# A change to a kernel

A Trainium2 kernel in raw Bass. Each change is traced through the code before it is run; then its result is given, and at the end why.

## The inputs

From the reference program:

~~~python
kernel_name = 'mk_recurrent_d2_jaxref_r8_53f242'
~~~

The reference program's inputs, by name, type and shape:

~~~text
L0_attn_x: float32 [8, 512, 128]
L0_attn_Wq: float32 [2, 128, 128]
L0_attn_Wk: float32 [128, 128]
L0_attn_Wv: float32 [128, 128]
L0_attn_Wo: float32 [128, 256]
L0_ffn_router_w: float32 [8, 128]
L0_ffn_w1_w: float32 [8, 512, 128]
L0_ffn_w1_b: float32 [8, 512]
L0_ffn_w2_w: float32 [8, 128, 512]
L0_ffn_w2_b: float32 [8, 128]
L0_ffn_wg_w: float32 [8, 512, 128]
L0_ffn_wg_b: float32 [8, 512]
L1_attn_conv_w: float32 [128, 7]
L1_attn_norm1_w: float32 [128]
L1_attn_norm2_w: float32 [128]
L1_attn_Wdecay: float32 [128, 128]
L1_attn_bdecay: float32 [128]
L1_attn_Wgate: float32 [128, 128]
L1_attn_bgate: float32 [128]
L1_attn_state_scale: float32 []
L1_attn_Wk: float32 [128, 32]
L1_attn_M: float32 [32, 32]
L1_attn_Wmem: float32 [32, 128]
L1_attn_mem_scale: float32 []
L1_attn_Wc: float32 [384, 128]
L1_attn_bc: float32 [128]
L1_attn_Wup: float32 [128, 512]
L1_attn_Wg: float32 [128, 512]
L1_attn_Wdown: float32 [512, 128]
L1_ffn_weight: float32 [128, 128]
L1_ffn_aux_weight1: float32 [128, 128]
L1_ffn_aux_weight2: float32 [128, 128]
L1_ffn_bias: float32 [128]
~~~

## The kernel

This version passes the check below. Parts that the changes do not touch are left out, as marked.

~~~python
from contextlib import ExitStack
import numpy as np
import concourse.bass as bass
from concourse import mybir
F32 = mybir.dt.float32
BF16 = mybir.dt.bfloat16
U32 = mybir.dt.uint32
I32 = mybir.dt.int32
ALU = mybir.AluOpType
ACT = mybir.ActivationFunctionType
AX = mybir.AxisListType
P = 128
NSEQ, SEQ = 8, 512
TPS = SEQ // P
NT = NSEQ * TPS
E, F = 8, 512
FC = F // P
TAPS = 7
PAD = TAPS - 1
SLOT_TILES = 2 * NT + E - 1
SLOTS = SLOT_TILES * P
ROW = P + 2
FILL = 9
# ... lines 24 to 27 left out
STEPS = [(3, 0), (0, 0), (3, 1), (0, 1), (2, 0), (1, 0), (2, 1), (1, 1)]
# ... lines 29 to 33 left out
SCAT_BURST = 4
# ... lines 35 to 37 left out
    return (SLOT_TILES + 1 - u) // 2
# ... lines 39 to 44 stand in the diff
C_PAD = C_TAG + 4 * NT
C_EXN = C_PAD + FILL
C_ALL = C_EXN + E
BELOW = -3.0e38
ULP_IS_P = P * 2.0 ** 23
V_N1, V_N2, V_BDEC, V_BGATE, V_BC, V_BF, V_CONV, V_ALL = 0, 1, 2, 3, 4, 5, 6, 6 + TAPS
def build(nc, t, out):
    ctx = ExitStack()
    with ctx:
        def sb(name, shape, dt=F32):
            return ctx.enter_context(nc.sbuf_tensor(name, shape, dt))
        def sem(name):
            return ctx.enter_context(nc.semaphore(name))
        X = sb("X", [P, NT, P])
        XR = sb("XR", [P, NT, ROW])
        XN = XR[:, :, 0:P]
        XNT = sb("XNT", [P, NT * P])
        SA = sb("SA", [P, NT, P])
        WGE = sb("WGE", [P, E, F])
        WB = WGE[:, 0:WBUFS, :]
        WU = WGE[:, WBUFS:WBUFS + 2, :]
        W1E = sb("W1E", [P, E, F])
        W2E = sb("W2E", [P, E, FC, P])
        SPARE = sb("SPARE", [P, E, F])
# ... lines 69 to 71 left out
        CST = sb("CST", [P, C_ALL])
        VEC = sb("VEC", [P, V_ALL])
        WQK = sb("WQK", [P, 3, P])
        ROUT = sb("ROUT", [P, E])
        VO = sb("VO", [P, 3, P])
        CVO = sb("CVO", [P, 2, P])
        YO = [sb(f"YO{u}", [P, P]) for u in range(2)]
        ROPE = sb("ROPE", [P, 4, SEQ])
# ... lines 80 to 84 left out
        WDN = sb("WDN", [P, FC, P])
# ... lines 86 to 94 left out
        ONB = sb("ONB", [P, P], BF16)
        HALF = sb("HALF", [P, NT])
        MEAN = sb("MEAN", [P, 1])
# ... lines 98 to 104 left out
        SLOT = sb("SLOT", [P, 2, NT], U32)
# ... lines 106 to 111 left out
            def take(self, *shape):
                n = int(np.prod(shape))
                v = self.over[:, self.at:self.at + n]
                self.at += n
                assert self.at <= self.size, self.at
                if len(shape) == 2:
                    v = v.rearrange("p (a b) -> p a b", a=shape[0])
                if len(shape) == 3:
                    v = v.rearrange("p (a b c) -> p a b c", a=shape[0], b=shape[1])
                return v
# ... lines 122 to 127 stand in the diff
        IXF = r.take(2, NT)
        SH = r.take(NT, E)
        SUME = r.take(NT)
# ... lines 131 to 136 stand in the diff
        SUMT = r.take(E)
        REM = r.take(E)
        TCN = r.take(E)
        CTL = r.take(E)
        POS = r.take(NT, E)
        PIC = r.take(2, NT * E)
        SLF = r.take(2, NT)
        CM2 = r1.take(SLOT_TILES, E)
        TEF = r1.take(SLOT_TILES)
        ONES = r1.take(E)
        ZERO = r1.take(FILL, ROW)
        WQS = r1.take(3, P)
# ... lines 149 to 152 left out
        rb = Region()
        QT, U = [None, None], [None, None]
        for u in (NB % 2, 1 - NB % 2):
            if u != NB % 2:
# ... lines 157 to 164 stand in the diff
        NM = rb.take(NS)
        DEN = rb.take(NS)
        RD = rb.take(NS)
        rc = Region()
        rc.at = kept_in_c
        XT = [rc.take(P) for _ in range(2)]
        ZB = [rc.take(FC, P) for _ in range(2)]
        HT = [rc.take(FC, P) for _ in range(2)]
        free = [w[:, e, :] for w in (WGE, SPARE) for e in range(E)]
        def take():
            return free.pop(0)
# ... lines 176 to 180 left out
        SQR = take()
        H2 = take()
        G1 = take()
        OF = take()
        LOC = take()
# ... lines 186 to 193 left out
        SSE, RS = (small[:, (16 + n) * TPS:(17 + n) * TPS] for n in range(2))
# ... lines 195 to 205 left out
        UU = W1E[:, 0:FC, :]
        SIL = W1E[:, FC:FC + 2, :]
        HP1 = W2E[:].rearrange("p e c d -> p (e c d)")[:, 0:PAD + SEQ]
        CUM = W2E[:].rearrange("p e c d -> p (e c d)")[:, 2 * SEQ:3 * SEQ + 1]
        MIXL = W2E[:].rearrange("p e c d -> p (e c d)")[:, 4 * SEQ:5 * SEQ]
        Y0 = XR[:].rearrange("p n d -> p (n d)")[:, 0:NT * P].rearrange("p (n d) -> p n d", d=P)
        Y1 = XNT[:].rearrange("p (n d) -> p n d", d=P)
        B = [ctx.enter_context(nc.psum_tensor(f"bank{i}", [P, 512], F32)) for i in range(8)]
        slots_x = nc.dram_tensor("slots_x", [SLOTS, ROW], F32, kind="Internal").ap()
        rows_y = nc.dram_tensor("rows_y", [2 * TOKENS + FILL * P, P], F32, kind="Internal").ap()
        ident = CST[:, C_ID:C_ID + P]
# ... lines 217 to 223 stand in the diff
        ld_l1 = sem("ld_l1")
        dve_own = sem("dve_own")
# ... lines 226 to 231 stand in the diff
        a_ve = sem("a_ve")
        a_xn = sem("a_xn")
# ... lines 234 to 239 stand in the diff
        r_exp = sem("r_exp")
        r_m = sem("r_m")
        r_cnt = sem("r_cnt")
        r_cnt_out = sem("r_cnt_out")
# ... lines 244 to 247 left out
        r_slot = sem("r_slot")
# ... lines 249 to 253 left out
        proj_full = sem("proj_full")
        proj_free = sem("proj_free")
        qk_done = sem("qk_done")
# ... lines 257 to 261 left out
        pt_done = sem("pt_done")
# ... lines 263 to 275 left out
        c_ht = sem("c_ht")
# ... lines 277 to 291 stand in the diff
        d_f1, d_fg, d_g, d_u, d_sil, d_uu, d_dn, d_s, d_of, d_ot, d_out, d_st = (
# ... lines 293 to 309 left out
        def locals_done(b):
# ... lines 311 to 316 stand in the diff
        def roots_bank(b):
# ... lines 318 to 328 stand in the diff
        slots_x_b = slots_x.rearrange("(n r) d -> r n d", r=BLK)
        rows_y_t = rows_y[0:2 * TOKENS, :].rearrange("(k n p) d -> p k n d", k=2, p=P)
# ... lines 331 to 340 stand in the diff
            sp.dma_start(MWK[:, 0:32], t["m"]).then_inc(ld_l1, 16)
# ... lines 342 to 344 left out
            for n in range(8):
                first, end = FILL * n, min(FILL * (n + 1), SLOT_TILES)
                sp.dma_start(slots_x[first * P:end * P, :].rearrange("(p j) d -> p j d", p=P),
                             ZERO[:, 0:end - first, :]).then_inc(zero_out, 16)
# ... lines 349 to 360 left out
                load_expert(n - PACE, n - PACE)
            for e in range(E):
                sp.wait_ge(proj_full, PACE + WBUFS + e)
                sp.dma_start(SPARE[:, e, :], t["wgu"][:, e, F:2 * F]).then_inc(ld_moe, 16)
            for e in range(E):
                sp.wait_ge(proj_full, PACE + WBUFS + E + e // 2)
                sp.dma_start(W2E[:, e, :, :], t["w2"][:, e, :, :]).then_inc(ld_moe, 16)
            sp.wait_ge(proj_full, 4 * NB)
# ... lines 369 to 398 left out
                sp.wait_ge(c_st[u], 16 * stores(u))
# ... lines 400 to 406 stand in the diff
            for half in range(2):
                sp.wait_ge(d_out, NSEQ + half)
                sp.dma_start(out_r[:, half_tiles(half), :], X[:, half_tiles(half), :]).then_inc(d_st, 16)
            sp.wait_ge(d_st, 16 * (NSEQ + 1))
        @block.gpsimd
        def _(pool):
            pool.memset(ONB[:], 1.0).then_inc(one_set, 1)
# ... lines 414 to 432 stand in the diff
            pool.wait_ge(r_exp, 1)
            pool.wait_ge(r_gate0, 1)
            pool.tensor_tensor(GATE[1], DIF, GATE[0], ALU.mult).then_inc(r_gate1, 1)
# ... lines 436 to 438 left out
            pool.wait_ge(r_slot, 1)
            out_rows = [0]
            def send_rows(k, group):
                for n in range(group * SCAT_BURST, (group + 1) * SCAT_BURST):
                    pool.indirect_dma_start(
                        out=slots_x, out_offset=bass.IndirectOffsetOnAxis(ap=SLOT[:, k, n:n + 1], axis=0),
# ... lines 445 to 448 left out
            def second_tags(group):
                tiles = slice(group * SCAT_BURST, (group + 1) * SCAT_BURST)
                pool.tensor_copy(XR[:, tiles, P:], TAG[:, 1, tiles, :]).then_inc(tagged, 1)
# ... lines 452 to 462 stand in the diff
                pool.wait_ge(tagged, group + 3)
                send_rows(1, group + 1)
                landed()
            pool.wait_ge(scat, 16 * 2 * NT)
            pool.wait_ge(w_c3, 1)
            pool.wait_ge(w_am, TAPS - KEPT)
            pool.tensor_tensor(TAPW[:, PAD - KEPT, :], TAPW[:, PAD - KEPT, :], CHN[:, 0, :], ALU.add).then_inc(w_ready, 1)
            def rows_of(first, end, part):
                pool.wait_ge(tags_ld, 16 * part)
                pool.tensor_copy(DST[:, first:end], TAGS[:, first:end, 0]).then_inc(dst_set, 1)
# ... lines 473 to 483 left out
            def front(b):
                tiles = slice(b * TPS, (b + 1) * TPS)
                pool.wait_ge(d_g0, b + 1)
                pool.tensor_tensor(Y0[:, tiles, :], Y0[:, tiles, :], SA[:, tiles, :], ALU.mult).then_inc(d_sg, 1)
            def add_x(b):
                tiles = slice(b * TPS, (b + 1) * TPS)
# ... lines 490 to 513 left out
            def rms(b):
                pool.wait_ge(d_sse, b + 1)
# ... lines 516 to 522 stand in the diff
            pool.memset(ZERO1, 0.0).then_inc(d_zero, 1)
            pool.memset(HIGH, DECAY_HI).then_inc(d_zero, 1)
            pool.wait_ge(d_mo, 1)
            both(1)
            pool.wait_ge(d_x1, 1)
# ... lines 528 to 555 left out
        def _(pe):
            pe.wait_ge(one_set, 1)
            def keep_warm(bank, times):
                for _ in range(times):
# ... lines 560 to 566 stand in the diff
                    n = b * TPS + i
                    mm = pe.matmul(B[6][:, n * E:(n + 1) * E], XNT[:, n * P:(n + 1) * P], ROUT[:],
                                   start=True, stop=True)
                mm.then_inc(a_lg, 1)
            def transposes(b):
# ... lines 572 to 575 left out
                for i in range(TPS):
                    mm = pe.transpose(B[4 + b % 2][:, i * P:(i + 1) * P], XN[:, b * TPS + i, :], ident)
                mm.then_inc(a_tr, 1)
            def value_output():
                pe.wait_ge(ld_attn, 16 * N_ATTN)
                for h in range(2):
                    mm = pe.matmul(B[7][:, h * P:(h + 1) * P], VO[:, 0, :], VO[:, 1 + h, :], start=True, stop=True)
                mm.then_inc(vo_done, 1)
            def project(b, u, part):
# ... lines 585 to 599 stand in the diff
                            pe.wait_ge(proj_free, 4 * b + 3)
                        mm = pe.matmul(B[i // 2][:, (i % 2) * 2 * P:(i % 2 + 1) * 2 * P], xt[:, i * P:(i + 1) * P],
                                       CVO[:].rearrange("p h d -> p (h d)"), start=True, stop=True)
                mm.then_inc(proj_full, 1)
            def scores(b, u, k):
                i, h = STEPS[k]
                if k == 0:
                    pe.wait_ge(qk_done, 3 * b + 3)
# ... lines 608 to 610 left out
                bank = B[2 + k % 2]
                pe.matmul(bank[:, 0:(i + 1) * P], QT[u][h][:, i * P:(i + 1) * P], QT[u][2][:, 0:(i + 1) * P],
                          start=True, stop=False)
                pe.matmul(bank[:, i * P:(i + 1) * P], identb, maskb, start=False, stop=True).then_inc(s_full, 1)
            def turn(b, k):
# ... lines 616 to 625 stand in the diff
                for j in range(i + 1):
                    mm = pe.transpose(B[4 + k % 2][:, j * P:(j + 1) * P], PR[k % 2][:, j * P:(j + 1) * P], ident)
                mm.then_inc(t_done, 1)
            def weigh(b, u, k):
                i, h = STEPS[k]
                n = NS * b + k
                pe.wait_ge(pt_done, n + 1)
# ... lines 633 to 639 stand in the diff
# ... lines 640 to 643 left out
                for j in range(i + 1):
                    mm = pe.matmul(reg, PT[k % 2][:, j * P:(j + 1) * P], U[u][:, j, h * P:(h + 1) * P],
                                   start=(j == 0), stop=(j == i))
# ... lines 647 to 662 stand in the diff
                    if not (first and k < 1):
                        turn(b if k >= 1 else b - 1, (k - 1) % NS)
                    if not (first and k < 2):
# ... lines 666 to 670 left out
            def composite(step):
                if step == 0:
                    pe.wait_ge(ld_l1, 16 * N_L1)
# ... lines 674 to 682 left out
                if step == 2:
                    pe.wait_ge(w_c2, 1)
                    pe.wait_ge(w_gf, 1)
                    pe.matmul(B[7][:, 2 * P:3 * P], MWK[:, 32:], CHN[0:32, 1, :], start=True, stop=True
                              ).then_inc(w_t3, 1)
            for b in range(NSEQ):
# ... lines 689 to 714 stand in the diff
# ... lines 715 to 717 left out
            def c_gate(j, u, q):
# ... lines 719 to 722 left out
                for c in range(FC):
                    mm = pe.matmul(B[1 + u][:, c * P:(c + 1) * P], WB[:, q, c * P:(c + 1) * P], XT[u],
                                   start=True, stop=True)
                mm.then_inc(c_g, 1)
            def c_up(j, u, q):
# ... lines 728 to 730 left out
                for c in range(FC):
                    mm = pe.matmul(B[3 + u][:, c * P:(c + 1) * P], WU[:, u, c * P:(c + 1) * P], XT[u],
                                   start=True, stop=True)
                mm.then_inc(c_h, 1)
            def c_down(j, u, e):
# ... lines 736 to 738 left out
                for c in range(FC):
                    mm = pe.matmul(B[5 + u][:, 0:P], HT[u][:, c, :], W2E[:, bass.ds(e, 1), c, :], start=(c == 0),
# ... lines 741 to 937 left out
        def _(dve):
            own = [0]
            def link(ins):
                own[0] += 1
# ... lines 942 to 956 stand in the diff
                dve.wait_ge(a_rstd, b + 1)
                dve.scalar_tensor_tensor(out=NMR[:, tiles], in0=MV[:, tiles, 0], scalar=-1.0, in1=RSTD[:, tiles],
# ... lines 959 to 1018 stand in the diff
                dve.reciprocal(GATE[0], SUME).then_inc(r_gate0, 1)
            def experts(part):
                if part == 0:
                    link(dve.tensor_tensor(CM2, CTL[:, None, :].broadcast_to([P, SLOT_TILES, E]),
                                           CST[:, C_TILE:C_TILE + SLOT_TILES, None].broadcast_to([P, SLOT_TILES, E]),
                                           ALU.is_le))
                if part == 1:
                    link(dve.tensor_reduce(TEF, CM2, AX.X, ALU.add))
                if part == 2:
                    dve.tensor_scalar(TEXP[:], TEF, float(E - 1), None, ALU.min).then_inc(r_texp, 1)
            def rope(b, u, part):
                rope_begin(b, part)
# ... lines 1031 to 1056 stand in the diff
                dve.wait_ge(pv_done, NS * b + (k + 1))
# ... lines 1058 to 1060 left out
                dve.scalar_tensor_tensor(out=SA[:, bass.ds(b * TPS + i, 1), :].rearrange("p a d -> p (a d)"), in0=reg,
                                         scalar=RD[:, k:k + 1], in1=O0[c], op0=ALU.mult, op1=ALU.add
                                         ).then_inc(o_done, 1)
            def row_max(b, k):
                i, _ = STEPS[k]
                dve.wait_ge(s_full, NS * b + (k + 1))
                dve.tensor_reduce(NM[:, k:k + 1], B[2 + k % 2][:, 0:(i + 1) * P], AX.X, ALU.max,
# ... lines 1068 to 1070 left out
                dve.reciprocal(RD[:, k:k + 1], DEN[:, k:k + 1]).then_inc(rd_done, 1)
# ... lines 1072 to 1083 stand in the diff
                        d_first_product()
                    if k in (5, 6):
# ... lines 1086 to 1095 stand in the diff
                        if k == 6:
# ... lines 1097 to 1099 left out
            def finish(b):
                denominator(b, NS - 1)
# ... lines 1102 to 1111 stand in the diff
                attend(i * 2 + 2, 0)
            finish(NB - 1)
            def c_out(j, q, e):
                u = q % 2
                dve.wait_ge(c_y, j + 1)
                dve.tensor_tensor(YB[u][:, None, :], B[5 + u][:, None, 0:P], B2E[:, bass.ds(e, 1), :], ALU.add
# ... lines 1118 to 1169 left out
            def tiles(b):
                return bass.ds(b * TPS, TPS)
            def d_early_gate(b):
                dve.wait_ge(d_th, b + 1)
                y = Y0[:, tiles(b), :]
# ... lines 1175 to 1181 stand in the diff
                dve.tensor_tensor(SA[:, 0:TPS, :], Y0[:, 0:TPS, :], SA[:, 0:TPS, :], ALU.mult).then_inc(d_sg, 1)
            def d_first_gate():
                dve.wait_ge(d_th, 1)
                dve.wait_ge(d_sg, 1)
                dve.scalar_tensor_tensor(out=Y0[:, 0:TPS, :], in0=SIL[:, 0, :].rearrange("p (i d) -> p i d", d=P),
                                         scalar=1.0, in1=SA[:, 0:TPS, :], op0=ALU.add, op1=ALU.mult).then_inc(d_g0, 1)
                dve.wait_ge(d_g0, 1)
# ... lines 1189 to 1396 left out
            for half in range(2):
                d_last_gate(half)
            for half in range(2):
                d_last_add(half)
        @block.scalar
        def _(act):
# ... lines 1403 to 1417 stand in the diff
                    act.wait_ge(w_t1, 1)
                    act.wait_ge(w_f1, 1)
                    act.activation(CHN[0:32, 0, :], B[7][0:32, 0:P], ACT.Copy).then_inc(w_c1, 1)
                    act.activation(CHN[:, 2, :], B[7][:, 3 * P:4 * P], ACT.Copy).then_inc(w_d1, 1)
                if step == 1:
                    act.wait_ge(w_t2, 1)
                    act.wait_ge(w_f2, 1)
                    act.activation(CHN[0:32, 1, :], B[7][0:32, P:2 * P], ACT.Copy).then_inc(w_c2, 1)
                    act.activation(GF[:], B[7][:, 0:P], ACT.Copy).then_inc(w_gf, 1)
                if step == 2:
                    act.wait_ge(w_t3, 1)
                    act.activation(CHN[:, 0, :], B[7][:, 2 * P:3 * P], ACT.Copy, scale=SCL[:, 1:2]).then_inc(w_c3, 1)
            for b in range(NSEQ):
# ... lines 1431 to 1440 stand in the diff
                if brought:
# ... lines 1442 to 1445 left out
            def exponent(b, k):
                i, _ = STEPS[k]
# ... lines 1448 to 1453 left out
            def turned(b, k):
                i, _ = STEPS[k]
# ... lines 1456 to 1468 left out
            def values(b, u):
                act.wait_ge(proj_full, 4 * b + 4)
                act.activation(U[u][:, 0:2, :], B[0][:].rearrange("p (i d) -> p i d", i=2), ACT.Copy)
                act.activation(U[u][:, 2:4, :], B[1][:].rearrange("p (i d) -> p i d", i=2), ACT.Copy
                               ).then_inc(proj_free, 1)
            def attend(b, u, first=False, last=False):
                for k in range(NS):
# ... lines 1476 to 1479 left out
                    if k == 0 and not first:
                        head0(b - 1, 3)
                    exponent(b, k)
# ... lines 1483 to 1488 stand in the diff
                                           scale=VEC[:, V_CONV + j:V_CONV + j + 1]).then_inc(w_am, 1)
                    if last:
# ... lines 1491 to 1494 left out
                if not last:
                    values(b + 1, 1 - u)
            def finish(b):
# ... lines 1498 to 1511 stand in the diff
# ... lines 1512 to 1515 left out
            def c_up_weights(j, u, e):
                if not (isinstance(j, int) and j < 2):
                    act.wait_ge(c_h, j - 1)
                act.activation(WU[:, u:u + 1, :], SPARE[:, bass.ds(e, 1), :], ACT.Copy).then_inc(c_wu, 1)
# ... lines 1520 to 1754 left out
~~~

## The check

Each version is built for the chip and then run in the instruction-level simulator with its race detector on. The run must end, and the outputs must be finite and agree with the reference within bounds. A version can fail by a data race, a semaphore race, a deadlock, NaN or inf, wrong values, a read of memory that it has not written, or a refusal by the build. The simulator fills memory that was never written with NaN and refuses most reads of bytes that still belong to an earlier tile.

## Change 1, to the kernel above

~~~diff
--- before.py
+++ after.py
@@ -39,6 +39,8 @@
 NB = NSEQ - 1
 LOCAL = 6
 KEPT = 4
+ROPE_AT = [(1, 3, 5), (1, 4, 6)]
+PROJECT_AT = [(1, 3, 5, 7), (1, 4, 6, 7)]
 COMBINE_AFTER = {2: 0, 3: 1, 6: 2, 7: 3}
 C_ID, C_MASK, C_LOW, C_RESET, C_TILE = 0, 128, 256, 384, 384 + E * (NT + 1)
 C_TAG = C_TILE + SLOT_TILES
@@ -122,6 +124,7 @@
         r = Region(W2E[:].rearrange("p e c d -> p (e c d)"), E * F)
         r1 = Region(W1E[:].rearrange("p e f -> p (e f)"), E * F)
         ST = r.take(NT, 6)
+        LGS = r.take(NT, E)
         LG2 = r.take(NT, E)
         HIT = r.take(NT, E)
         TOP = r.take(2, NT)
@@ -131,6 +134,8 @@
         DIF = r.take(NT)
         OH = r.take(2, NT * E)
         MB = r.take(NT * E // 2).bitcast(BF16)
+        PIC4 = r.take(NT * E // 2)
+        PIC2 = r.take(NT * E // 4)
         LOWER = r.take(NT, E)
         TOTS = r.take(E, NT + 1)
         EXB = r.take(E, NT + 1)
@@ -157,8 +162,7 @@
                 kept_in_c = rb.at
             QT[u] = [rb.take(SEQ) for _ in range(3)]
             U[u] = rb.take(TPS, 2 * P)
-        RT1 = rb.take(SEQ)
-        RT2 = rb.take(SEQ)
+        RT = [[rb.take(SEQ) for _ in range(2)] for _ in range(2)]
         PR = [rb.take(SEQ) for _ in range(2)]
         PT = [rb.take(SEQ) for _ in range(2)]
         O0 = [rb.take(P) for _ in range(4)]
@@ -217,7 +221,8 @@
         identb = BFC[:, 0, :]
         maskb = BFC[:, 1, :]
         lowb = BFC[:, 2, :]
-        ld_x = [sem(f"ld_x{b}") for b in range(NSEQ)]
+        rows_in = [sem(f"rows_in{b}") for b in range(NSEQ)]
+        ld_first = sem("ld_first")
         ld_const = sem("ld_const")
         ld_attn = sem("ld_attn")
         ld_moe = sem("ld_moe")
@@ -226,6 +231,7 @@
         pool_own = sem("pool_own")
         prep = sem("prep")
         one_set = sem("one_set")
+        a_st = sem("a_st")
         a_mv = sem("a_mv")
         a_rstd = sem("a_rstd")
         a_nmr = sem("a_nmr")
@@ -234,6 +240,11 @@
         a_tr = sem("a_tr")
         a_xnt = sem("a_xnt")
         a_lg = sem("a_lg")
+        lg_out = sem("lg_out")
+        r_own = sem("r_own")
+        r_scan = sem("r_scan")
+        r_top = sem("r_top")
+        r_mask = sem("r_mask")
         vo_done = sem("vo_done")
         cvo_done = sem("cvo_done")
         r_sh = sem("r_sh")
@@ -277,15 +288,13 @@
         c_y = sem("c_y")
         c_yo = sem("c_yo")
         c_st = [sem("c_st0"), sem("c_st1")]
-        done = sem("done")
         w_t1, w_c1, w_t2, w_c2, w_t3, w_c3, w_f1, w_d1, w_f2, w_ready = (
             sem(n) for n in ("w_t1", "w_c1", "w_t2", "w_c2", "w_t3", "w_c3", "w_f1", "w_d1", "w_f2", "w_ready"))
         w_am = sem("w_am")
         w_gf = sem("w_gf")
         table_used = sem("table_used")
-        d_gat = [sem(f"d_gat{b}") for b in range(NSEQ)]
-        d_mo, d_g0, d_sg, d_x1, d_mv, d_r, d_xn, d_tr, d_xnt, d_ht = (
-            sem(n) for n in ("d_mo", "d_g0", "d_sg", "d_x1", "d_mv", "d_r", "d_xn", "d_tr", "d_xnt", "d_ht"))
+        d_mo, d_g0, d_sg, d_x1, d_mv, d_xn, d_tr, d_xnt, d_ht = (
+            sem(n) for n in ("d_mo", "d_g0", "d_sg", "d_x1", "d_mv", "d_xn", "d_tr", "d_xnt", "d_ht"))
         d_dg, d_td, d_tg, d_cum, d_w, d_v, d_sta, d_comb, d_taps, d_mix, d_sq, d_ss, d_sse, d_rs, d_bc, d_h2 = (
             sem(n) for n in ("d_dg", "d_td", "d_tg", "d_cum", "d_w", "d_v", "d_sta", "d_comb", "d_taps", "d_mix",
                              "d_sq", "d_ss", "d_sse", "d_rs", "d_bc", "d_h2"))
@@ -311,6 +320,12 @@
             return (LOCAL - 1) * b
         def half_tiles(half):
             return slice(NT - TPS + half * TPS // 2, NT - TPS + (half + 1) * TPS // 2)
+        WIDE = [P, NT, E]
+        def by_expert(v):
+            return v.rearrange("p (n e) -> p n e", e=E)
+        numbers = CST[:, None, C_EXN:C_EXN + E].broadcast_to(WIDE)
+        def on_vector(b):
+            return 2 if b in (2, 5, 7) else 1
         LAST_DOWN, LAST_BACK = (7, 4), (5, 6)
         def mixed(b):
             return MIXL if b == NSEQ - 1 else MIX
@@ -318,11 +333,9 @@
             return 0 if b == NSEQ - 1 else 7
         def back_bank(b):
             return 1 if b == NSEQ - 2 else 5
-        def swapped(b, part):
-            return 2 + part % 2 if b == 0 else 1 - part % 2
         def half_cols(half):
             return slice(half * SEQ // 2, (half + 1) * SEQ // 2)
-        N_CONST, N_ATTN, N_MOE, N_L1, N_UP = 2, 4, 3 + 2 * E, 6, 3
+        N_CONST, N_ATTN, N_MOE, N_L1, N_UP = 1, 4, 3 + 2 * E, 6, 3
         x_in = t["x"].rearrange("(b i p) d -> b p i d", b=NSEQ, p=P)
         out_r = out.rearrange("(n p) d -> p n d", p=P)
         slots_x_t = slots_x.rearrange("(j p) d -> p j d", p=P)
@@ -331,10 +344,12 @@
         @block.sync
         def _(sp):
             for b in range(NSEQ):
-                sp.dma_start(X[:, b * TPS:(b + 1) * TPS, :], x_in[b]).then_inc(ld_x[b], 16)
+                sp.dma_start(X[:, b * TPS:(b + 1) * TPS, :], x_in[b]).then_inc(rows_in[b], 16)
                 if b == 0:
-                    sp.dma_start(CST[:], t["consts"]).then_inc(ld_const, 16)
-                    sp.dma_start(ROUT[:], t["router"]).then_inc(ld_const, 16)
+                    sp.dma_start(CST[:, 0:P], t["consts"][:, 0:P]).then_inc(ld_first, 16)
+                    sp.dma_start(ROUT[:], t["router"]).then_inc(ld_first, 16)
+                if b == 3:
+                    sp.dma_start(CST[:, P:], t["consts"][:, P:]).then_inc(ld_const, 16)
             for name, dst, count in (("wqk", WQK, ld_attn), ("wqs", WQS, ld_attn), ("rope", ROPE, ld_attn),
                                      ("vo", VO, ld_attn), ("vec", VEC, ld_l1), ("w3", W3, ld_l1), ("wmt", WMT, ld_l1)):
                 sp.dma_start(dst[:], t[name]).then_inc(count, 16)
@@ -400,7 +415,7 @@
             for b in range(NSEQ):
                 for k, y in ((0, Y0), (1, Y1)):
                     sp.dma_start(y[:, b * TPS:(b + 1) * TPS, :], rows_y_t[:, k, b * TPS:(b + 1) * TPS, :]
-                                 ).then_inc(d_gat[b], 16)
+                                 ).then_inc(rows_in[b], 16)
             with sp.Fori(0, NSEQ - 1) as b:
                 sp.wait_ge(d_out, b + 1)
                 sp.dma_start(out_r[:, bass.ds(b * TPS, TPS), :], X[:, bass.ds(b * TPS, TPS), :]).then_inc(d_st, 16)
@@ -414,19 +429,49 @@
             pool.memset(HALF[:], -0.5).then_inc(pool_own, 1)
             pool.memset(ONES[:], 1.0).then_inc(prep, 1)
             pool.memset(ZERO, 0.0).then_inc(zero_set, 1)
-            for b in range(NSEQ):
+            def roots(b):
                 tiles = slice(b * TPS, (b + 1) * TPS)
                 pool.wait_ge(a_ve, b + 1)
                 pool.wait_ge(pool_own, 1)
                 pool.tensor_tensor(RSTD[:, tiles], VE[:, tiles], HALF[:, tiles], ALU.pow).then_inc(a_rstd, 1)
-                if b == 0:
+            routed = [0]
+            def link(ins):
+                routed[0] += 1
+                ins.then_inc(r_own, 1)
+                pool.wait_ge(r_own, routed[0])
+            def turned_half(part):
+                pool.wait_ge(proj_free, part + 1)
+                pool.tensor_tensor(QT[0][part], RT[part % 2][0], RT[part % 2][1], ALU.subtract).then_inc(qk_done, 1)
+            def slots(k):
+                picked = PIC[:, k, :]
+                link(pool.tensor_tensor(picked, POS.rearrange("p n e -> p (n e)"), OH[:, k, :], ALU.mult))
+                four = PIC4.rearrange("p (n e) -> p n e", e=E // 2)
+                two = PIC2.rearrange("p (n e) -> p n e", e=E // 4)
+                each = by_expert(picked)
+                link(pool.tensor_tensor(four, each[:, :, 0:4], each[:, :, 4:8], ALU.add))
+                link(pool.tensor_tensor(two, four[:, :, 0:2], four[:, :, 2:4], ALU.add))
+                link(pool.tensor_tensor(SLF[:, k, :, None], two[:, :, 0:1], two[:, :, 1:2], ALU.add))
+                pool.tensor_copy(SLOT[:, k, :], SLF[:, k, :]).then_inc(r_slot, 1)
+            for b in range(NSEQ):
+                roots(b)
+                if b == 4:
                     pool.wait_ge(ld_const, 16 * N_CONST)
                     pool.wait_ge(zero_set, 1)
                     pool.tensor_copy(ZERO[:, :, P:P + 1], CST[:, C_PAD:C_PAD + FILL, None]).then_inc(zero_set, 1)
             pool.tensor_copy(BFC[:].rearrange("p a b -> p (a b)"), CST[:, 0:3 * P]).then_inc(prep, 1)
+            for part in range(3):
+                turned_half(part)
+            pool.wait_ge(lg_out, 1)
+            pool.wait_ge(r_top, 2)
+            pool.tensor_tensor(DIF, TOP[:, 1, :], TOP[:, 0, :], ALU.subtract).then_inc(r_sh, 1)
+            pool.tensor_tensor(SH, LGS, TOP[:, 0, :, None].broadcast_to(WIDE), ALU.subtract).then_inc(r_sh, 1)
             pool.wait_ge(ld_l1, 16 * N_L1)
             pool.tensor_scalar(WST[:], W3[:, 3, :], SCL[:, 0:1], 0.5, ALU.mult, ALU.mult).then_inc(w_ready, 1)
             pool.tensor_scalar(HB[:], VEC[:, V_BDEC:V_BGATE + 1], 0.5, None, ALU.mult).then_inc(w_ready, 1)
+            pool.wait_ge(r_cnt_out, 1)
+            pool.wait_ge(r_scan, 1)
+            link(pool.tensor_tensor(POS, LOWER, EXB[:, :, 0:NT].rearrange("p e n -> p n e"), ALU.add))
+            slots(0)
             pool.wait_ge(a_xn, NSEQ)
             pool.wait_ge(a_xn2, NSEQ)
             pool.wait_ge(a_tr, NSEQ)
@@ -452,11 +497,15 @@
             pool.wait_ge(tagged, 1)
             for group in range(0, NT // SCAT_BURST, 2):
                 send_rows(0, group)
+                if group == 0:
+                    slots(1)
                 landed()
                 send_rows(0, group + 1)
                 second_tags(group)
                 landed()
                 pool.wait_ge(tagged, group + 2)
+                if group == 0:
+                    pool.wait_ge(r_slot, 2)
                 send_rows(1, group)
                 second_tags(group + 1)
                 landed()
@@ -516,7 +565,7 @@
                 pool.tensor_tensor(RS, SSE, HALF[:, 0:TPS], ALU.pow).then_inc(d_rs, 1)
             def both(b):
                 tiles = slice(b * TPS, (b + 1) * TPS)
-                pool.wait_ge(d_gat[b], 16 * 2)
+                pool.wait_ge(rows_in[b], 16 * 3)
                 pool.tensor_tensor(Y0[:, tiles, :], Y0[:, tiles, :], Y1[:, tiles, :], ALU.add).then_inc(d_mo, 1)
             pool.memset(CUM[:, 0:1], 1.0).then_inc(d_zero, 1)
             pool.memset(HP1[:, 0:PAD], 0.0).then_inc(d_zero, 1)
@@ -560,7 +609,7 @@
                     pe.matmul(B[bank][:].rearrange("p (a b) -> p a b", b=P), ONB[:],
                               ONB[:, None, :].broadcast_to([P, 4, P]), start=True, stop=True)
             keep_warm(0, WARM_UP)
-            pe.wait_ge(ld_const, 16 * N_CONST)
+            pe.wait_ge(ld_first, 16 * 2)
             def router(b):
                 pe.wait_ge(a_xnt, b + 1)
                 for i in range(TPS):
@@ -585,15 +634,19 @@
                 xt = XNT[:, b * SEQ:(b + 1) * SEQ]
                 if part == 0:
                     pe.wait_ge(a_xnt, b + 1)
-                free = 4 * b + ({0: 0, 1: 1, 2: 2, 3: 3} if b == 1 else {0: 0, 1: 0, 2: 1, 3: 2})[part]
+                if part == 0 and b == 0:
+                    pe.wait_ge(ld_attn, 16 * N_ATTN)
+                free = 4 * b + {0: 0, 1: 0, 2: 1, 3: 2}[part]
                 if free > 0:
                     pe.wait_ge(proj_free, free)
+                if b == 1 and part == 1:
+                    pe.wait_ge(r_cnt_out, 1)
                 if part == 3 and b == 0:
                     pe.wait_ge(cvo_done, 1)
                 if part < 3:
                     mm = pe.matmul(B[part % 2][:], WQK[:, part, :], xt, start=True, stop=True)
-                    if b < 2:
-                        mm = pe.matmul(B[swapped(b, part)][:], WQS[:, part, :], xt, start=True, stop=True)
+                    if b == 0:
+                        mm = pe.matmul(B[2 + part % 2][:], WQS[:, part, :], xt, start=True, stop=True)
                 else:
                     for i in (2, 3, 0, 1):
                         if i == 0:
@@ -616,10 +669,7 @@
                 i, h = STEPS[k]
                 n = NS * b + k
                 if isinstance(b, int) and n == 0:
-                    keep_warm(4, 6)
-                if isinstance(b, int) and n in (2, 3):
-                    pe.wait_ge(pt_done, n - 1)
-                    keep_warm(4 + k % 2, 3)
+                    keep_warm(4, 4)
                 pe.wait_ge(exp_done, n + 1)
                 if not (isinstance(b, int) and n < 3):
                     pe.wait_ge(pt_done, n - 1)
@@ -633,7 +683,10 @@
                 if k == 0:
                     pe.wait_ge(proj_free, 4 * b + 4)
                 if isinstance(b, int) and n < 2:
-                    pe.wait_ge(r_sh if n == 0 else r_cnt_out, 1)
+                    if n == 0:
+                        pe.wait_ge(lg_out, 1)
+                    else:
+                        pe.wait_ge(w_c3, 1)
                 if h == 0:
                     c = TPS * b + {0: -1, 1: 0, 4: 1, 5: 2}[k]
                     if not (isinstance(c, int) and c <= 0):
@@ -647,16 +700,17 @@
                 mm.then_inc(pv_done, 1)
             def count():
                 pe.wait_ge(r_m, 1)
-                pe.wait_ge(w_c3, 1)
-                pe.wait_ge(one_set, 1)
                 pe.wait_ge(prep, 3)
-                pe.matmul(B[7][:, NT * E:2 * NT * E], ONB[:], MB, start=True, stop=True)
-                pe.matmul(B[7][:, 0:NT * E], lowb, MB, start=True, stop=True).then_inc(r_cnt, 1)
+                pe.wait_ge(proj_free, 4)
+                pe.matmul(B[1][:, NT * E:2 * NT * E], ONB[:], MB, start=True, stop=True)
+                pe.matmul(B[1][:, 0:NT * E], lowb, MB, start=True, stop=True).then_inc(r_cnt, 1)
             def attend(b, u, first=False, last=False):
                 for k in range(NS):
                     scores(b, u, k)
-                    if not last and k in (1, 3, 5, 7):
-                        project(b + 1, 1 - u, (k - 1) // 2)
+                    if b == 0 and k == 2:
+                        count()
+                    if not last and k in PROJECT_AT[b == 0]:
+                        project(b + 1, 1 - u, PROJECT_AT[b == 0].index(k))
                     if last and k == 1:
                         pe.wait_ge(c_yo, SLOT_TILES)
                         keep_warm(0, 5)
@@ -689,26 +743,21 @@
                 transposes(b)
                 if b == 0:
                     keep_warm(3, 6)
-                if 1 <= b <= 3:
-                    keep_warm(3, 3)
+                if 1 <= b <= 4:
+                    keep_warm(3, 2)
                 if b >= 1:
                     router(b - 1)
-                if b == 3:
+                if b == 6:
+                    project(0, 0, 0)
+                    project(0, 0, 1)
+                if b == 7:
                     value_output()
-                if b == 5:
-                    project(0, 0, 0)
             router(NSEQ - 1)
-            project(0, 0, 1)
             composite(0)
             project(0, 0, 2)
             composite(1)
             keep_warm(5, 3)
             composite(2)
-            pe.wait_ge(w_gf, 1)
-            pe.wait_ge(prep, 3)
-            keep_warm(5, 16)
-            count()
-            keep_warm(5, 4)
             project(0, 0, 3)
             attend(0, 0, first=True)
             for i in range(NB // 2):
@@ -942,15 +991,18 @@
                 ins.then_inc(dve_own, 1)
                 dve.wait_ge(dve_own, own[0])
             def stats(b):
-                dve.wait_ge(ld_x[b], 16)
+                dve.wait_ge(rows_in[b], 16)
                 for n in range(b * TPS, (b + 1) * TPS):
                     s = dve.bn_stats(ST[:, n, :], X[:, n, :])
-                link(s)
+                s.then_inc(a_st, 1)
+            def moments(b):
+                dve.wait_ge(a_st, b + 1)
                 for n in range(b * TPS, (b + 1) * TPS):
                     s = dve.bn_aggr(MV[:, n, :], ST[:, n, :])
                 s.then_inc(a_mv, 1)
+            def radicand(b):
+                tiles = slice(b * TPS, (b + 1) * TPS)
                 dve.wait_ge(a_mv, b + 1)
-                tiles = slice(b * TPS, (b + 1) * TPS)
                 dve.tensor_scalar(VE[:, tiles], MV[:, tiles, 1], LN_EPS, None, ALU.add).then_inc(a_ve, 1)
             def spread(b):
                 tiles = slice(b * TPS, (b + 1) * TPS)
@@ -959,60 +1011,53 @@
                                          op0=ALU.mult, op1=ALU.mult).then_inc(a_nmr, 1)
             def normalise(b):
                 dve.wait_ge(a_rstd, b + 1)
-                for n in range(b * TPS, b * TPS + 1):
+                for n in range(b * TPS, b * TPS + on_vector(b)):
                     s = dve.tensor_scalar(XN[:, n, :], X[:, n, :], MV[:, n, 0:1], RSTD[:, n:n + 1], ALU.subtract,
                                           ALU.mult)
                 s.then_inc(a_xn, 1)
             stats(0)
-            spread(0)
-            normalise(0)
+            moments(0)
+            radicand(0)
             stats(1)
-            for b in range(1, NSEQ):
-                if b + 1 < NSEQ:
+            for b in range(NSEQ):
+                if b >= 1 and b + 1 < NSEQ:
                     stats(b + 1)
                 spread(b)
+                if b + 1 < NSEQ:
+                    moments(b + 1)
                 normalise(b)
-            def by_expert(v):
-                return v.rearrange("p (n e) -> p n e", e=E)
-            def choose(k, lg):
-                top, index = TOP[:, k, :], IXF[:, k, :]
-                iexn = CST[:, None, C_EXN:C_EXN + E].broadcast_to([P, NT, E])
-                link(dve.tensor_reduce(top, lg, AX.X, ALU.max))
-                link(dve.tensor_tensor(HIT, lg, top[:, :, None].broadcast_to([P, NT, E]), ALU.is_equal))
-                link(dve.tensor_tensor(HIT, HIT, iexn, ALU.mult))
-                link(dve.tensor_reduce(index, HIT, AX.X, ALU.min))
-                link(dve.tensor_tensor(by_expert(OH[:, k, :]), iexn, index[:, :, None].broadcast_to([P, NT, E]),
+                if b + 1 < NSEQ:
+                    radicand(b + 1)
+            def choose(k):
+                logits = LG2 if k else LGS
+                if k == 0:
+                    dve.wait_ge(lg_out, 1)
+                dve.tensor_reduce(TOP[:, k, :], logits, AX.X, ALU.max).then_inc(r_top, 1)
+                dve.wait_ge(r_top, k + 1)
+                link(dve.tensor_tensor(HIT, logits, TOP[:, k, :, None].broadcast_to(WIDE), ALU.is_equal))
+                link(dve.tensor_tensor(HIT, HIT, numbers, ALU.mult))
+                link(dve.tensor_reduce(IXF[:, k, :], HIT, AX.X, ALU.min))
+            def mark(k):
+                link(dve.tensor_tensor(by_expert(OH[:, k, :]), numbers, IXF[:, k, :, None].broadcast_to(WIDE),
                                        ALU.is_equal))
-            def choose_both():
-                logits = by_expert(B[6][:, 0:NT * E])
-                dve.wait_ge(a_lg, NSEQ)
-                choose(0, logits)
-                link(dve.scalar_tensor_tensor(out=LG2, in0=by_expert(OH[:, 0, :]), scalar=BELOW, in1=logits,
-                                              op0=ALU.mult, op1=ALU.add))
-                choose(1, LG2)
-                dve.tensor_tensor(MB, OH[:, 0, :], OH[:, 1, :], ALU.add).then_inc(r_m, 1)
-                dve.tensor_tensor(SH, logits, TOP[:, 0, :, None].broadcast_to([P, NT, E]), ALU.subtract)
-                dve.tensor_tensor(DIF, TOP[:, 1, :], TOP[:, 0, :], ALU.subtract).then_inc(r_sh, 1)
-            def slots(part):
-                if part == 0:
-                    dve.wait_ge(r_cnt_out, 1)
-                    link(dve.tensor_reduce(SUMT, TOTS[:, :, 1:], AX.X, ALU.add))
-                    link(dve.tensor_scalar(REM, SUMT, (P - 1) / 2, ULP_IS_P, ALU.add, ALU.add))
-                    link(dve.tensor_scalar(TCN, REM, ULP_IS_P, None, ALU.subtract))
-                    dve.wait_ge(prep, 3)
-                    link(dve.tensor_tensor_scan(CTL, ONES, TCN, 0.0, ALU.mult, ALU.add))
-                    link(dve.tensor_tensor(TOTS[:, :, 0], CTL, TCN, ALU.subtract))
-                if part == 1:
-                    link(dve.tensor_tensor_scan(EXB.rearrange("p e n -> p (e n)"),
-                                                CST[:, C_RESET:C_RESET + E * (NT + 1)],
-                                                TOTS.rearrange("p e n -> p (e n)"), 0.0, ALU.mult, ALU.add))
-                    link(dve.tensor_tensor(POS, LOWER, EXB[:, :, 0:NT].rearrange("p e n -> p n e"), ALU.add))
-                if part == 2:
-                    link(dve.tensor_tensor(PIC, POS.rearrange("p n e -> p (n e)")[:, None, :].broadcast_to([P, 2, NT * E]),
-                                           OH, ALU.mult))
-                    link(dve.tensor_reduce(SLF.rearrange("p k n -> p (k n)"),
-                                           PIC.rearrange("p k (n e) -> p (k n) e", e=E), AX.X, ALU.add))
-                    dve.tensor_copy(SLOT[:], SLF).then_inc(r_slot, 1)
+                if k == 0:
+                    dve.scalar_tensor_tensor(out=LG2, in0=by_expert(OH[:, 0, :]), scalar=BELOW,
+                                             in1=LGS, op0=ALU.mult, op1=ALU.add
+                                             ).then_inc(r_mask, 1)
+                    dve.wait_ge(r_mask, 1)
+                else:
+                    dve.tensor_tensor(MB, OH[:, 0, :], OH[:, 1, :], ALU.add).then_inc(r_m, 1)
+            def offsets():
+                dve.wait_ge(r_cnt_out, 1)
+                link(dve.tensor_reduce(SUMT, TOTS[:, :, 1:], AX.X, ALU.add))
+                link(dve.tensor_scalar(REM, SUMT, (P - 1) / 2, ULP_IS_P, ALU.add, ALU.add))
+                link(dve.tensor_scalar(TCN, REM, ULP_IS_P, None, ALU.subtract))
+                dve.wait_ge(prep, 3)
+                link(dve.tensor_tensor_scan(CTL, ONES, TCN, 0.0, ALU.mult, ALU.add))
+                link(dve.tensor_tensor(TOTS[:, :, 0], CTL, TCN, ALU.subtract))
+                dve.tensor_tensor_scan(EXB.rearrange("p e n -> p (e n)"),
+                                       CST[:, C_RESET:C_RESET + E * (NT + 1)],
+                                       TOTS.rearrange("p e n -> p (e n)"), 0.0, ALU.mult, ALU.add).then_inc(r_scan, 1)
             def gates():
                 dve.wait_ge(r_exp, 1)
                 link(dve.tensor_reduce(SUME, SH, AX.X, ALU.add))
@@ -1031,26 +1076,28 @@
                 rope_end(b, u, part)
             def rope_begin(b, part):
                 tab = 2 if part == 2 else 0
-                m = 3 * b + part
                 dve.wait_ge(proj_full, 4 * b + (part + 1))
-                if m > 0:
-                    dve.wait_ge(qk_done, m)
                 bank = B[part % 2]
                 half = P // 2
-                dve.tensor_tensor(RT1, bank[:], ROPE[:, tab, :], ALU.mult)
-                if b < 2:
-                    dve.tensor_tensor(RT2, B[swapped(b, part)][:], ROPE[:, tab + 1, :], ALU.mult).then_inc(proj_free, 1)
-                else:
-                    dve.tensor_tensor(RT2[0:half], bank[half:P, :], ROPE[half:P, tab + 1, :], ALU.mult)
+                first, second = RT[part % 2 if b == 0 else 0]
+                if b == 0:
+                    if part == 2:
+                        dve.wait_ge(qk_done, 1)
+                    dve.tensor_tensor(first, bank[:], ROPE[:, tab, :], ALU.mult)
+                    dve.tensor_tensor(second, B[2 + part % 2][:], ROPE[:, tab + 1, :], ALU.mult).then_inc(proj_free, 1)
+                    return
+                dve.wait_ge(qk_done, 3 * b + part)
+                dve.tensor_tensor(first, bank[:], ROPE[:, tab, :], ALU.mult)
+                dve.tensor_tensor(second[0:half], bank[half:P, :], ROPE[half:P, tab + 1, :], ALU.mult)
             def rope_end(b, u, part):
                 tab = 2 if part == 2 else 0
                 bank = B[part % 2]
                 half = P // 2
-                if b >= 2:
-                    dve.tensor_tensor(RT2[half:P], bank[0:half, :], ROPE[0:half, tab + 1, :], ALU.mult
-                                      ).then_inc(proj_free, 1)
+                first, second = RT[0]
+                dve.tensor_tensor(second[half:P], bank[0:half, :], ROPE[0:half, tab + 1, :], ALU.mult
+                                  ).then_inc(proj_free, 1)
                 dve.wait_ge(proj_free, 4 * b + (part + 1))
-                dve.tensor_tensor(QT[u][part], RT1, RT2, ALU.subtract if b < 2 else ALU.add).then_inc(qk_done, 1)
+                dve.tensor_tensor(QT[u][part], first, second, ALU.add).then_inc(qk_done, 1)
             def combine(b, c):
                 k = {0: 2, 1: 3, 2: 6, 3: 7}[c]
                 i, _ = STEPS[k]
@@ -1072,12 +1119,16 @@
             def attend(b, u, first=False, last=False):
                 for k in range(NS):
                     row_max(b, k)
+                    if b == 0 and k == 0:
+                        choose(1)
+                    if b == 0 and k == 1:
+                        mark(1)
                     if not (first and k == 0):
                         denominator(b if k else b - 1, (k - 1) % NS)
-                    if b == 0 and k == 0:
+                    if b == 0 and k == 3:
+                        offsets()
+                    if b == 0 and k == 4:
                         gates()
-                    if b == 0 and 1 <= k <= 3:
-                        slots(k - 1)
                     if last and k == 4:
                         d_first_both()
                     if last and k == 5:
@@ -1086,10 +1137,10 @@
                         combine(b, k - 5)
                     if k in (1, 2) and not first:
                         combine(b - 1, k + 1)
-                    if k in (1, 3, 5) and not last:
-                        rope_begin(b + 1, (k - 1) // 2)
-                    if k in (2, 4, 6) and not last:
-                        rope_end(b + 1, 1 - u, (k - 2) // 2)
+                    if k in ROPE_AT[b == 0] and not last:
+                        rope_begin(b + 1, ROPE_AT[b == 0].index(k))
+                    if k - 1 in ROPE_AT[b == 0] and not last:
+                        rope_end(b + 1, 1 - u, ROPE_AT[b == 0].index(k - 1))
                     if b == 1 and k in (1, 3, 5):
                         experts((k - 1) // 2)
                     if last:
@@ -1102,10 +1153,10 @@
                 combine(b, 2)
                 combine(b, 3)
             dve.wait_ge(ld_attn, 16 * N_ATTN)
-            rope(0, 0, 0)
-            choose_both()
-            rope(0, 0, 1)
-            rope(0, 0, 2)
+            for part in range(3):
+                rope_begin(0, part)
+            choose(0)
+            mark(0)
             attend(0, 0, first=True)
             for i in range(NB // 2):
                 attend(i * 2 + 1, 1)
@@ -1175,7 +1226,7 @@
                 dve.scalar_tensor_tensor(out=y, in0=SIL[:, b, :].rearrange("p (i d) -> p i d", d=P), scalar=1.0, in1=y,
                                          op0=ALU.add, op1=ALU.mult).then_inc(d_g0, 1)
             def d_first_both():
-                dve.wait_ge(d_gat[0], 16 * 2)
+                dve.wait_ge(rows_in[0], 16 * 3)
                 dve.tensor_tensor(Y0[:, 0:TPS, :], Y0[:, 0:TPS, :], Y1[:, 0:TPS, :], ALU.add).then_inc(d_mo, 1)
             def d_first_product():
                 dve.wait_ge(d_mo, 1)
@@ -1403,15 +1454,18 @@
             act.wait_ge(one_set, 1)
             act.activation(MEAN[:], ONB[:, 0:1], ACT.Copy, scale=1.0 / P).then_inc(prep, 1)
             def normalise(b):
-                act.wait_ge(ld_x[b], 16)
+                act.wait_ge(rows_in[b], 16)
                 act.wait_ge(a_nmr, b + 1)
-                for n in range(b * TPS + 1, (b + 1) * TPS):
+                for n in range(b * TPS + on_vector(b), (b + 1) * TPS):
                     s = act.activation(XN[:, n, :], X[:, n, :], ACT.Identity, bias=NMR[:, n:n + 1],
                                        scale=RSTD[:, n:n + 1])
                 s.then_inc(a_xn2, 1)
             def transposed(b):
                 act.wait_ge(a_tr, b + 1)
                 act.activation(XNT[:, b * SEQ:(b + 1) * SEQ], B[4 + b % 2][:], ACT.Copy).then_inc(a_xnt, 1)
+            def logits_out():
+                act.wait_ge(a_lg, NSEQ)
+                act.activation(LGS.rearrange("p n e -> p (n e)"), B[6][:, 0:NT * E], ACT.Copy).then_inc(lg_out, 1)
             def composite(step):
                 if step == 0:
                     act.wait_ge(ld_l1, 16 * N_L1)
@@ -1431,10 +1485,10 @@
                 normalise(b)
                 if b >= 1:
                     transposed(b - 1)
-                if b == 4:
-                    act.wait_ge(vo_done, 1)
-                    act.activation(CVO[:].rearrange("p h d -> p (h d)"), B[7][:, 0:2 * P], ACT.Copy).then_inc(cvo_done, 1)
             transposed(NSEQ - 1)
+            logits_out()
+            act.wait_ge(vo_done, 1)
+            act.activation(CVO[:].rearrange("p h d -> p (h d)"), B[7][:, 0:2 * P], ACT.Copy).then_inc(cvo_done, 1)
             for step in range(3):
                 composite(step)
             def bring_table(func):
@@ -1483,6 +1537,10 @@
                     if not (first and k == 0):
                         turned(b if k else b - 1, (k - 1) % NS)
                     if isinstance(b, int) and b == 0:
+                        if k == 2:
+                            counted()
+                        if k == 3:
+                            exponents()
                         if k >= 4 and k - 4 + KEPT < TAPS:
                             j = k - 4 + KEPT
                             act.activation(TAPW[:, k - 4, :], W3[:, 2, :], ACT.Copy,
@@ -1498,14 +1556,14 @@
                 turned(b, NS - 1)
                 head0(b, 3)
                 bring_table(ACT.Gelu if b < NSEQ - 1 else ACT.Silu)
-            def routed():
-                act.wait_ge(r_sh, 1)
+            def counted():
+                act.wait_ge(r_cnt, 1)
+                act.activation(TOTS[:, :, 1:], B[1][:, NT * E:2 * NT * E].rearrange("p (n e) -> p e n", e=E), ACT.Copy)
+                act.activation(LOWER.rearrange("p n e -> p (n e)"), B[1][:, 0:NT * E], ACT.Copy).then_inc(r_cnt_out, 1)
+            def exponents():
+                act.wait_ge(r_sh, 2)
                 act.activation(SH, SH, ACT.Exp)
                 act.activation(DIF, DIF, ACT.Exp).then_inc(r_exp, 1)
-                act.wait_ge(r_cnt, 1)
-                act.activation(TOTS[:, :, 1:], B[7][:, NT * E:2 * NT * E].rearrange("p (n e) -> p e n", e=E), ACT.Copy)
-                act.activation(LOWER.rearrange("p n e -> p (n e)"), B[7][:, 0:NT * E], ACT.Copy).then_inc(r_cnt_out, 1)
-            routed()
             values(0, 0)
             attend(0, 0, first=True)
             for i in range(NB // 2):
~~~

### Trace

1. Hunks in order.
 - Constants `ROPE_AT`, `PROJECT_AT`: positions of rope and projection, indexed by `b == 0`.
 - Region `r` (over W2E): adds `LGS`, `PIC4`, `PIC2`. Region `rb`: `RT1`/`RT2` become four `RT` buffers.
 - Semaphores: `ld_x` and `d_gat` merge into `rows_in`; new `ld_first`, `a_st`, `lg_out`, `r_own`, `r_scan`, `r_top`, `r_mask`; `done`, `d_r` go.
 - Helpers `by_expert`, `numbers`, `on_vector`; `swapped` goes; `N_CONST` 2 to 1.
 - SP: CST is loaded in two parts (0:P under `ld_first`, P: under `ld_const` at b==3).
 - Pool: `turned_half`, `slots`, DIF, SH and POS move here; `slots(1)` sits between scatters.
 - PE: `ld_first` wait; `project(0,0,0)` and `(0,0,1)` move to b==6; `value_output` from b==3 to b==7; `count` moves to B[1] inside `attend`.
 - DVE: statistics pipelined; `choose`, `mark`, `offsets`; rope for b==0 stops at the products.
 - ACT: `logits_out`; the CVO copy moves from b==4 to after `transposed(NSEQ - 1)`; `counted`, `exponents` in `attend`.

2. Space in `r`, with NT=32, E=8: ST 192, LGS, LG2 and HIT 768, TOP and IXF 128, SH 256, SUME and DIF 64, OH 512, MB 128, PIC4 128, PIC2 64, LOWER 256, TOTS and EXB 528, four of 8 make 32, POS 256, PIC 512, SLF 64. The total is 3888 against 4096, so the assert holds. `rb` grows by 1024 floats; its size stands in lines left out.

3. `rows_in[b]`: can the wait for 16 be met by a gather? Gathers are issued after `sp.wait_ge(c_st[u], 16 * stores(u))`, far behind the first waits, and the later waits ask for 48, all three DMAs. Closed.

4. Statistics: `s.then_inc(a_st, 1)` and `dve.wait_ge(a_st, b + 1)` cover bn_stats to bn_aggr; `a_mv` covers MV to VE. `on_vector(b)` divides four tiles consistently, since ACT starts at `b * TPS + on_vector(b)`. Closed.

5. Rope for b==0. Parts 0, 1, 2 use RT[0], RT[1], RT[0]; part 2 waits `qk_done` 1, Pool's subtraction for part 0. Pool waits `proj_free` part+1, raised by the second product. For b==1 part 0, DVE waits `qk_done` 3, Pool's last. DVE's first increment of `qk_done` therefore follows Pool's third, so the counts stay unambiguous. All Pool operands here are SBUF, hence legal for that engine.

6. Logits: ACT copies B[6] to `LGS` after `a_lg` 8. DVE `choose(0)` waits `lg_out`. `numbers` lies in CST[:, P:]; DVE has waited `qk_done` 1, and Pool raised that after `pool.wait_ge(ld_const, 16 * N_CONST)`. Ordered.

7. `count` writes B[1]. It waits `proj_free` 4, so `values(0, 0)` has read B[1]. `project(1, 1, 1)` at k==4 waits `r_cnt_out`. `r_m` comes from DVE `mark(1)` at k==1, which needs only `s_full` 2, so PE at k==2 does not block itself. `exponents` at k==3 waits `r_sh` 2, raised by Pool after `r_top` 2 from DVE at k==0. `gates` at k==4 follows `r_exp`. No cycle appears.

8. Pool `slots`: each step is linked through `r_own`; `slots(1)` is awaited by `pool.wait_ge(r_slot, 2)` before `send_rows(1, group)`. Does the W2E load overtake its reads of POS, OH, PIC, SLF? The load waits on `proj_full`, but SP's lines 349 to 360 and the values of PACE and WBUFS are left out, so this stays open and carries no weight.

9. The CST split. Pool does `pool.tensor_copy(BFC[:]..., CST[:, 0:3 * P])`, which includes columns 0:P, loaded under `ld_first`. Which wait on Pool covers it? Before it stand `a_ve` 1 to 8, `pool_own`, `ld_const` 16 and `zero_set`. The `a_ve` chain runs DVE and Pool on `rows_in` alone; no PE result enters it. The `ld_const` DMA, issued later on the same queue, stands between. The Trainium skill's DMA page says completion is not FIFO per issuing engine, although each semaphore write lands after earlier writes of its own SDMA engine. With both DMAs spread over all 16 engines the data may well have landed, but no semaphore states this order. It is a possible race that hinges on how the detector treats one queue.

10. The moved value product. `value_output` writes `B[7][:, h * P:(h + 1) * P]`, columns 0:256, and raises `vo_done`. ACT reads `B[7][:, 0:2 * P]` into CVO. `composite` also writes B[7]: ACT's reads show `B[7][0:32, 0:P]` and `B[7][:, 3 * P:4 * P]` for step 0. What holds `composite(0)` on PE until ACT has read CVO?

11. In the old order ACT did the CVO copy at b==4, before `transposed(7)`. PE's `router(NSEQ - 1)` waits `a_xnt` 8, raised by `transposed(7)`, so that wait also ordered the CVO read before `composite(0)`.

12. In the new order ACT runs `transposed(7)` (a_xnt = 8), `logits_out()`, which waits `a_lg` 8, then the `vo_done` wait and the copy. PE runs `router(7)` on `a_xnt` 8, raises `a_lg` to 8, then enters `composite(0)` directly. Its printed wait is `pe.wait_ge(ld_l1, 16 * N_L1)`, which concerns loads. No engine ties `ld_l1` to the CVO copy.

13. Does some other wait save it? `cvo_done` is awaited in `project` under `if part == 3 and b == 0`, after all three composites. ACT's `w_c1` and `w_d1` follow the CVO copy, but they can gate only step 1 onwards. Lines 674 to 682 are left out; a `cvo_done` wait there would make the one in `project` redundant, and the old order needed none. On the printed lines, step 0's matmuls into B[7] columns 0:128 are unordered with ACT's read of columns 0:256.

14. Timing does not mask it. After `router(7)`, ACT still has `logits_out` to run before the copy, while PE can go on at once if `ld_l1` is complete. The PSUM page warns that a TensorE write and a ScalarE read of one bank and quadrant collide without arbitration. The first part of CVO may also be overwritten before it is read.

15. Remaining PE places: `keep_warm(3, 2)` ends at b==4, before `project(0,0,1)` writes B[3] at b==6, all on PE. `project(0,0,2)` waits `proj_free` 1 before reusing B[0] and B[2]. `keep_warm(5, 3)` follows `a_xnt` 8, so ACT has read B[5]. These close.

16. Ranking. The strongest fault is the B[7] overlap between the CVO copy and `composite(0)`, whose old ordering through `a_xnt` was lost when the copy moved behind `transposed(7)`. The BFC read of CST columns 0:P without `ld_first` is a second, weaker one and would be met earlier. Both belong to the same kind. The forecast is a data race; the doubt left is the unprinted part of `composite`.

Verdict before the run: it fails with a data race (chance of passing: 24 in 100).

### Result

The version failed with a data race.

~~~text
RaceCondition: Single-core race (core 0)
WRITE(W2E) without proper synchronization with prior op READ(W2E) which is Pool instruction #39, but this WRITE is only synchronized with Pool instructions through #33. The current op is SDMA packets on HWDGE queue of SP (qSPDynamicHW) engines 0,1,2,3,4,5,6,7,8,9,10,11,12,13,14,15 (#46 on engine 0).
Prior Instruction I-501 :  PL TensorTensor out=[dt.float32@W2E_set+3568:[[4096, 128], [1, 256]]] in=[dt.float32@W2E_set+3056:[[4096, 128], [1, 256]], dt.float32@W2E_set+1664:[[4096, 128], [1, 256]]] op=AluOpType.mult  update:S[r_own]++1
Current Instruction I-146 :  SP DMACopy wait:S[proj_full]>=24 out=[dt.float32@W2E_set+1536:[[4096, 128], [1, 512]]] in=[dt.float32@in_w2_set+1536:[[4096, 128], [1, 512]]] queue=qSPDynamicHW mode=Copy oob_is_err=True cce_op=AluOpType.bypass single_packet=False ant_dge_precooked=True  update:S[ld_moe]+=16
~~~

## Trying a fix

Step 8 left this open. The write is SP's `W2E` load into column 1536, so `e` is 3, waiting for `proj_full` 24. The read is Pool's #39, the first multiply of `slots(1)`: `POS` at 3056, `OH[:, 1]` at 1664, `PIC[:, 1]` at 3568. Columns 1664 to 1919 of `OH` lie inside 1536 to 2047. The change moved the second slot choice to Pool behind the first scatters. `proj_full` follows PE, and the write is ordered only behind Pool's instructions through #33. The repair must hold these loads until `slots(1)` ends. Its last copy raises `r_slot` to 2, behind every linked read. One wait before the loop covers all eight loads, including those over `MB`, `PIC4`, `PIC2`, `POS`, `PIC` and `SLF`, and keeps `slots(1)` where the change put it.

~~~diff
--- before.py
+++ after.py
@@ -378,4 +378,5 @@
                 sp.wait_ge(proj_full, PACE + WBUFS + e)
                 sp.dma_start(SPARE[:, e, :], t["wgu"][:, e, F:2 * F]).then_inc(ld_moe, 16)
+            sp.wait_ge(r_slot, 2)
             for e in range(E):
                 sp.wait_ge(proj_full, PACE + WBUFS + E + e // 2)
~~~

Only Pool raises `r_slot`, once per `slots` call, so 2 means both chains are over. `slots(1)` needs the first scatters issued and, on the printed lines, nothing that SP issues after this wait, so no cycle is expected. No space changes. The run got past the places of steps 9 and 10 before this load, which weakens those suspicions. The remaining risk is a later fault in unprinted phases that this stop hid. Chance of passing: 77 in 100.

The patched version passed the check.

The run confirms that the reported pair is ordered and that the waits let the program end; it was not run on a chip. The patch cures the fault but holds the loads for `e` 0 to 2 too, which end at column 1535, below all that `slots(1)` touches. That overlap is given up.

## Why change 1 failed

The rule comes from the message, and the architecture page of the Trainium skill agrees: engines run independently, and unsynchronised access is a real hazard. In the earlier kernel DVE did this work with `link` during block 0. DVE's later `proj_free` increments held back later projections, so `proj_full` implied that the reads were done. A chip could compute slots from overwritten `OH`. How often is not run.

The trace in hindsight. Right outcome, wrong cause: the verdict rested on B[7].

Step 8 asked the deciding question. "carries no weight" is false: the `W2E` loads are printed, and `sp.wait_ge(proj_full, 4 * NB)` after them bounds sensible thresholds by 28. The message gives 24 for e = 3, so PACE + WBUFS = 15. No printed PE wait covers `slots(1)`.

Step 9, "no semaphore states this order", is false: both CST loads span 128 partitions, so k = 16, and `ld_const`'s strongly ordered increments land after each engine's earlier writes. The second fault that step 16 ranks falls with it.

Steps 12 to 14 and 16 rested on left-out composite lines; the facts in steps 10 and 11 stand. "The strongest fault is the B[7] overlap" is false: the reported pair is in W2E. The patched version keeps the B[7] code and passed; what orders it is not printed.

To carry over. When a computation moves to another engine and its scratch memory is later overwritten, check that the waits before the overwriting instruction still imply that the moved accesses are complete, since the old order may have come only through the former engine.
